# A change to a kernel

A Trainium2 kernel in Tile. Each change is traced through the code before it is run; then its result is given, and at the end why.

## The inputs

From the reference program:

~~~python
kernel_name = 'mk_flamingo_gated_d2_seqx_r8_573f72'
~~~

The reference program's inputs, by name, type and shape:

~~~text
x: float32 [8, 128, 512]
ctx_4096: float32 [8, 128, 512]
mask_BxSxS2_bk0: bool [8, 128, 128]
g_xattn: float32 [2]
g_ffn: float32 [2]
L0_xattn_position_bias: float32 [32, 128, 128]
L0_xattn_ln_weight: float32 [512]
L0_xattn_w_q: float32 [4096, 512]
L0_xattn_w_k: float32 [4096, 512]
L0_xattn_w_v: float32 [4096, 512]
L0_xattn_w_out: float32 [512, 4096]
L0_ffn_qweight: int32 [64, 512]
L0_ffn_qzeros: int32 [4, 64]
L0_ffn_scales: float32 [4, 512]
L0_ffn_bias: float32 [512]
L1_xattn_Wq_w: float32 [512, 512]
L1_xattn_Wq_b: float32 [512]
L1_xattn_Wk_w: float32 [512, 512]
L1_xattn_Wk_b: float32 [512]
L1_xattn_fn_w: float32 [512]
L1_xattn_qn_w: float32 [512]
L1_xattn_kn_w: float32 [512]
L1_ffn_base_W: float32 [512, 512]
L1_ffn_base_b: float32 [512]
L1_ffn_router_W: float32 [15, 512]
L1_ffn_router_b: float32 [15]
L1_ffn_A: float32 [8, 16, 512]
L1_ffn_B: float32 [8, 512, 16]
L1_ffn_expert_map: int32 [15]
~~~

## The kernel

This version passes the check below. Parts that the changes do not touch are left out, as marked.

~~~python
from contextlib import ExitStack, contextmanager
import concourse.bass as bass
import concourse.tile as tile
from concourse import mybir
from concourse.masks import make_identity
from concourse._compat import with_exitstack
F32 = mybir.dt.float32
F32R = mybir.dt.float32r
BF16 = mybir.dt.bfloat16
I32 = mybir.dt.int32
U8 = mybir.dt.uint8
AF = mybir.ActivationFunctionType
ALU = mybir.AluOpType
AX = mybir.AxisListType
P = 128
NB = 8
D = 512
NDC = D // P
H = 32
NP = H // 2
NU = 2 * H
HALF = NB // 2
BY_PAIR = [b for j in range(HALF) for b in (j, j + HALF)]
NR = 15
Q32 = 32
NQ = P // Q32
NE = 8
RANK = 16
MASKED = 1e30
BANKS = {"mm": 3, "sc": 2, "av": 3}
TAGS = {
    "page": 14, "v": 15, "wo": 8, "raw": 7, "kq": 6, "s": 3, "moved": 2, "pT": 2, "bias": 2,
    "pr": 4, "sel": 4,
}
LAG = 3
OUT_LAG = 6
def pipeline(starts):
    starts, running = list(starts), []
    while starts or running:
        if starts:
            running = starts.pop(0)[::-1] + running
        left = []
        for c in running:
            try:
                next(c)
                left.append(c)
            except StopIteration:
                pass
        running = left
@with_exitstack
def kernel_body(
    ctx: ExitStack,
    tc: tile.TileContext,
    x: bass.AP,
    cx: bass.AP,
    ctxT: bass.AP,
    mask: bass.AP,
    g_xattn: bass.AP,
# ... lines 59 to 61 left out
    wq: bass.AP,
    wk: bass.AP,
    wv: bass.AP,
    wo: bass.AP,
# ... lines 66 to 85 left out
):
    ORD = (mybir.EngineType.PE,)
    SC_NAMES = ("k", "h1", "h2", "h3")
    nc = tc.nc
    sb = ctx.enter_context(tc.tile_pool(name="sb", bufs=1))
    small = ctx.enter_context(tc.tile_pool(name="small", bufs=3))
    dram = ctx.enter_context(tc.tile_pool(name="dram", bufs=2, space=bass.MemoryType.DRAM))
    psum = ctx.enter_context(tc.tile_pool(name="psum", bufs=1, space=bass.MemoryType.PSUM))
    def keep(shape, name, dtype=F32):
        return sb.tile(shape, dtype, tag=name, name=name)
    def slot(shape, tag, name, dtype=F32):
        return sb.tile(shape, dtype, tag=tag, name=name, bufs=TAGS[tag])
    def page(shape, name, dtype=F32R):
        return slot(shape, "page", name, dtype)
    def wide_row(tag, name, dtype=F32):
        return slot([P, D], tag, name, dtype)
    def ptile(shape, tag, name):
        return psum.tile(shape, F32, tag=tag, name=name, bufs=BANKS[tag])
    def wide(t):
        return t.bitcast(F32)
    marks = {}
    def mark(name, inst):
        marks[name] = inst.ins
    @contextmanager
    def behind(*names):
        with ExitStack() as stack:
            for name in names:
                stack.enter_context(tc.issue_after(marks[name]))
            yield
    @contextmanager
    def in_order(*engines):
        traced = nc.cur_bb.bb.instructions
        start = len(traced)
        yield
        for engine in engines:
            last = None
            for inst in nc.cur_bb.bb.instructions[start:]:
                if inst.engine == engine:
                    if last is not None:
                        tc.add_manual_dep(
                            inst,
                            last.name,
                            mybir.DependencyInfo(
                                mybir.DependencyClass.NoSync, mybir.DependencyReason.DATA
                            ),
                            reason="in order",
                        )
                    last = inst
    def split(high, low, src, low_engine=None):
        mark("high", nc.scalar.copy(high, src))
        mark("low", (low_engine or nc.vector).tensor_tensor(low, src, wide(high), ALU.subtract))
    def product(out, terms, start=True, stop=True, **more):
        n = len(terms)
        for i, ((lh, ll), (rh, rl)) in enumerate(terms):
            first, last = start and i == 0, stop and i == n - 1
            nc.tensor.matmul(out, lhsT=lh, rhs=rh, start=first, stop=False, **more)
            nc.tensor.matmul(out, lhsT=lh, rhs=rl, start=False, stop=False, **more)
            nc.tensor.matmul(out, lhsT=ll, rhs=rh, start=False, stop=last, **more)
    RIGHT = {"P1": "B11", "P5": "T1", "P6": "T2", "P2": "B21", "P7": "T3", "P4": "T4", "P3": "B22"}
    HK = NDC // 2
    N = HK * P
    def left_parts(a11, a12, a21, a22, more, engine, put):
# ... lines 148 to 164 left out
        yield
    def seven(name, left, right, kept, done, tokens=None):
        shape = [P, HALF * P] if tokens is None else [P, 2, N]
        def times(out, which, start, stop):
            w, t = left[which], right[RIGHT[which]]
            if tokens is None:
                terms = [
                    (
                        (w[:, 0, bass.ts(dc, P)], w[:, 1, bass.ts(dc, P)]),
                        (t[:, 0, dc, :], t[:, 1, dc, :]),
                    )
                    for dc in range(HK)
                ]
                product(out, terms, start, stop, skip_group_check=True)
                return
            for j in range(2):
                cols = bass.ts(2 * tokens + j, P)
                terms = [
                    (
                        (t[:, 0, dc, cols], t[:, 1, dc, cols]),
                        (w[:, 0, bass.ts(dc, N)], w[:, 1, bass.ts(dc, N)]),
                    )
                    for dc in range(HK)
                ]
                product(out[:, j, :], terms, start and j == 0, stop, skip_group_check=True)
        c1 = ptile(shape, "mm", f"c1_{name}")
        times(c1, "P1", True, False)
        c11 = kept(0, 0)
        mark("copy", nc.scalar.copy(c11, c1))
        yield
        c3 = ptile(shape, "av", f"c3_{name}")
        times(c3, "P5", True, False)
        yield
        times(c1, "P6", False, False)
        c12 = kept(0, 1)
        mark("copy", nc.scalar.copy(c12, c1))
        yield
        c2 = ptile(shape, "sc", f"c2_{name}")
        times(c2, "P2", True, True)
        mark("add", nc.vector.tensor_tensor(c11, c2, c11, ALU.add))
        done(0, 0, c11)
        yield
        times(c1, "P7", False, False)
        c22 = kept(1, 1)
        mark("copy", nc.scalar.copy(c22, c1))
        nc.vector.tensor_tensor(c22, c3, c22, ALU.add)
        done(1, 1, c22)
        yield
        times(c1, "P4", False, True)
        c21 = kept(1, 0)
        mark("copy", nc.scalar.copy(c21, c1))
        done(1, 0, c21)
        yield
        times(c3, "P3", False, True)
        nc.vector.tensor_tensor(c12, c3, c12, ALU.add)
        done(0, 1, c12)
        yield
    def run(steps):
        for _ in steps:
            pass
    raws = {}
    def load(key, src, shape=(P, D)):
        t = slot(list(shape), "raw", f"raw_{key}")
        nc.sync.dma_start(out=t, in_=src)
        raws[key] = t
    def load_pair(kind, p):
        if p < NP:
            w = {"wk": wk, "wq": wq}[kind]
            for h in (2 * p, 2 * p + 1):
                load(f"{kind}_{h}", w[:, h])
    LEFT = ("P1", "P5", "P6", "P2", "P7", "P4", "P3")
    def pair_sums(kind, p):
        one, two = (raws.pop(f"{kind}_{h}") for h in (2 * p, 2 * p + 1))
        more = wide_row("raw", f"more_{kind}{p}")
        a11, a12, a21, a22, s1, s2 = (
            t[:, i * N : (i + 1) * N] for t in (one, two, more) for i in range(2)
        )
        nc.vector.tensor_tensor(s1, a21, a22, ALU.add)
        nc.vector.tensor_tensor(s2, s1, a11, ALU.subtract)
        nc.vector.tensor_tensor(a21, a11, a21, ALU.subtract)
        return dict(zip(LEFT, (a11, s1, s2, a12, a21, a22, s1)))
    def pair_parts(kind, p, sums, parts, by_pool=()):
        for which in LEFT:
            t = parts[which] = slot([P, 2, N], "v", f"{kind}{which}_{p}", F32R)
            with behind("copy"):
                split(t[:, 0], t[:, 1], sums[which], nc.gpsimd if which in by_pool else nc.vector)
            if which == "P2":
                nc.vector.tensor_tensor(sums["P3"], sums["P2"], sums["P6"], ALU.subtract)
            yield
    def load_quad(g):
        for i in range(2):
            for j in range(2):
                if g < H // 4:
                    load(f"wv{i}{j}_{g}", wv[:, 2 * g + i, 2 * j : 2 * j + 2])
                else:
                    src = wk1[:, 2 * j : 2 * j + 2, i * N : (i + 1) * N]
                    load(f"wv{i}{j}_{g}", src, (P, 2, N))
    quads = {}
    def quad_parts(g):
        blocks = [raws.pop(f"wv{i}{j}_{g}") for i in range(2) for j in range(2)]
        if g == H // 4:
            for n, t in enumerate(blocks):
                factor = fnw_p[:, n % 2 * 2 : n % 2 * 2 + 2].unsqueeze(2).to_broadcast([P, 2, N])
                nc.gpsimd.tensor_tensor(t, t, factor, ALU.mult)
            blocks = [t.rearrange("p a n -> p (a n)") for t in blocks]
        more = wide_row("raw", f"more_wv{g}")
        parts = quads[g] = {}
        pages = []
        def put(which, src):
            if len(parts) % 2 == 0:
                pages.append(page([P, 2, 2, D], f"wv{which}_{g}"))
            t = pages[-1][:, len(parts) % 2]
            by_vector = g < 2 and len(parts) % 2
            split(t[:, 0], t[:, 1], src, nc.vector if by_vector else nc.gpsimd)
            parts[which] = t
        yield from left_parts(*blocks, more, nc.vector if g < 2 else nc.gpsimd, put)
    wos = {}
    def load_wo(h):
        if h < H:
            load(f"wo_{h}", wo[:, h])
    def split_wo(h):
        t = raws.pop(f"wo_{h}")
        high, low = (wide_row("wo", f"wo_{n}{h}", F32R) for n in "hl")
        split(high, low, t, nc.gpsimd)
        wos[h] = high, low
    biases = {}
    def load_bias(g):
        if g < NP:
            t = slot([P, 2, P], "bias", f"bias_{g}")
            nc.sync.dma_start(out=t, in_=pbias[:, g * 2 : (g + 1) * 2])
            biases[g] = t
    load_pair("wk", 0)
    cx_raw = {}
    for half, dcs in ((0, (0, 1)), (1, (0, 1, 2, 3)), (0, (2, 3))):
        for dc in dcs:
            t = wide_row("wo", f"cxraw{half}{dc}")
            nc.sync.dma_start(out=t, in_=ctxT[:, dc, half * HALF * P : (half + 1) * HALF * P])
            cx_raw[half, dc] = t
    load_pair("wk", 1)
    lnw = wide_row("pT", "lnw")
    nc.sync.dma_start(out=lnw, in_=ln_w.partition_broadcast(P))
    xs = [keep([P, D], f"x{b}") for b in range(NB)]
    for b in BY_PAIR:
        nc.sync.dma_start(out=xs[b], in_=x[b])
    gates_in = keep([P, 4], "gates_in")
    nc.sync.dma_start(out=gates_in[:, 0:2], in_=g_xattn.partition_broadcast(P))
    nc.sync.dma_start(out=gates_in[:, 2:4], in_=g_ffn.partition_broadcast(P))
    mask_u8 = slot([P, NB, P], "moved", "mask_u8", U8)
    nc.sync.dma_start(out=mask_u8, in_=mask.rearrange("b q k -> q b k"))
    load_bias(0)
    ident = keep([P, P], "ident")
    make_identity(nc, ident)
    neghalf = keep([P, NB], "neghalf")
    nc.gpsimd.memset(neghalf, -0.5)
    tg = keep([P, 4], "tg")
    nc.scalar.activation(tg, gates_in, AF.Tanh)
    tgx0, tgx1, tgf0, tgf1 = (tg[:, i : i + 1] for i in range(4))
    def inverse_root(dst, ss, eps):
        nc.gpsimd.tensor_scalar(ss, ss, 1.0 / D, eps, ALU.mult, ALU.add)
        rsqrt(dst, ss)
    def rsqrt(dst, src):
        mark(
            "root", nc.gpsimd.tensor_tensor(dst, src, neghalf[:, : src.shape[1]], ALU.pow)
        )
    def over_free(w, n=P):
        return w.unsqueeze(2).to_broadcast([P, NDC, n])
    stats = keep([P, NB, 8], "stats")
    def normed(b):
        nc.vector.bn_stats(stats[:, b, 2:8], xs[b])
        nc.vector.bn_aggr(stats[:, b, 0:2], stats[:, b, 2:8])
        mean, var, r12 = (stats[:, b, i : i + 1] for i in range(3))
        nc.gpsimd.tensor_scalar(r12, var, 1.0 + 1e-5, 1e-10, ALU.mult, ALU.add)
        rsqrt(r12, r12)
        xq_b = wide_row("wo", f"xq_{b}")
        nc.vector.scalar_tensor_tensor(xq_b, xs[b], mean, lnw, ALU.subtract, ALU.mult)
        mark("xq", nc.scalar.activation(xq_b, xq_b, AF.Copy, scale=r12))
        return xq_b
    def right_pages(name):
        return {n: page([P, 2, HK, HALF * P], f"{name}{n}") for n in RIGHT.values()}
    def context_operands():
        ops = right_pages("cx")
        ops["B12"] = page([P, 2, HK, HALF * P], "cxB12")
        blocks = {
            n: [cx_raw.pop((half, 2 * inner + i)) for i in range(HK)]
            for n, half, inner in (("B11", 0, 0), ("B12", 1, 0), ("B21", 0, 1), ("B22", 1, 1))
        }
        def put(n, i, src):
            o = ops[n]
            split(o[:, 0, i, :], o[:, 1, i, :], src, (nc.gpsimd, nc.vector)[i])
        for n, pair in blocks.items():
            for i, t in enumerate(pair):
                put(n, i, t)
        yield ops
        b11, b12, b21, b22 = blocks.values()
        for n, dst, one, two in (
            ("T1", b11, b12, b11), ("T2", b11, b22, b11), ("T3", b12, b22, b12), ("T4", b21, b21, b11)
        ):
            for i in range(HK):
                nc.vector.tensor_tensor(dst[i], one[i], two[i], ALU.subtract)
                put(n, i, dst[i])
        yield ops
    def query_operands():
        ops = right_pages("xq")
        for j in range(HALF):
            rows = [normed(j), normed(j + HALF)]
            blocks = []
            for half in range(2):
                tp = ptile([P, NDC, P], ("av", "sc")[half], f"tpx_{j}_{half}")
                for dc in range(NDC):
                    nc.tensor.transpose(tp[:, dc, :], rows[half][:, bass.ts(dc, P)], ident)
                blocks += [tp[:, :HK], tp[:, HK:]]
            b11, b21, b12, b22 = blocks
            cols = bass.ts(j, P)
            def high(n, src):
                nc.scalar.copy(ops[n][:, 0, :, cols], src)
            def low(n, src, engine):
                o = ops[n]
                engine.tensor_tensor(o[:, 1, :, cols], src, wide(o[:, 0, :, cols]), ALU.subtract)
            def put(n, src):
                high(n, src)
                low(n, src, nc.gpsimd)
            def block(name):
                return slot([P, HK, P], "wo", f"x{name}_{j}")
# ... lines 388 to 390 left out
            for n, src in straight:
                high(n, src)
            nc.vector.tensor_tensor(t1, b12, first, ALU.subtract)
            nc.vector.tensor_tensor(t2, b22, t1, ALU.subtract)
            nc.vector.tensor_tensor(t4, b21, t2, ALU.subtract)
            for n, src in straight:
                low(n, src, nc.vector)
            yield
            nc.gpsimd.tensor_tensor(t3, t2, first, ALU.subtract)
            put("T1", t1)
            put("T2", t2)
# ... lines 402 to 405 left out
    stored = {
        (kind, p): dram.tile(
            [P, 4, HALF * P], F32, tag=f"{kind}{p}", name=f"{kind}_{p}", bufs=1
        )
        for kind in ("keys", "queries")
        for p in range(NP)
    }
    def project(kind, p, left, right):
        def kept(i, half):
            return slot([P, HALF * P], "kq", f"{kind}{i}{half}_{p}")
        def done(i, half, t):
            nc.sync.dma_start(out=stored[kind, p][:, 2 * i + half], in_=t)
        return seven(f"{kind[0]}{p}", left, right, kept, done)
    def project_plainly(kind, p, left, right):
        banks = {}
        for inner in range(2):
            for half in range(2):
                for i in range(2):
                    if inner == 0:
                        tag = ("mm", "av")[half]
                        banks[i, half] = ptile([P, HALF * P], tag, f"c{i}{half}_{kind[0]}{p}")
                    w, t = left[i], right[f"B{inner + 1}{half + 1}"]
                    terms = [
                        (
                            tuple(part[:, bass.ts(2 * inner + dc, P)] for part in w),
                            (t[:, 0, dc, :], t[:, 1, dc, :]),
                        )
                        for dc in range(HK)
                    ]
                    product(banks[i, half], terms, inner == 0, inner == 1)
        for (i, half), c in banks.items():
            t = slot([P, HALF * P], "kq", f"{kind}{i}{half}_{p}")
            mark("copy", nc.scalar.copy(t, c))
            nc.sync.dma_start(out=stored[kind, p][:, 2 * i + half], in_=t)
    fetched = {}
    def fetch(u):
        if u < NU:
            p, r = divmod(u, 4)
            half, i = divmod(r, 2)
            for kind in ("queries", "keys"):
                t = slot([P, HALF * P], "kq" if u > 2 else "wo", f"{kind[0]}_{u}")
                nc.sync.dma_start(out=t, in_=stored[kind, p][:, 2 * i + half])
                fetched[kind, u] = t
    def residual(i):
        bs = slice(2 * i, 2 * i + 2)
        mean, var = stats[:, bs, 0], stats[:, bs, 1]
        r, m = stats[:, bs, 3], stats[:, bs, 4]
        nc.gpsimd.tensor_scalar_add(r, var, 1e-5)
        rsqrt(r, r)
        nc.vector.tensor_scalar(r, r, tgx0, None, ALU.mult)
        nc.vector.scalar_tensor_tensor(m, mean, -1.0, r, ALU.mult, ALU.mult)
        nc.vector.tensor_scalar_add(r, r, 1.0)
        for b in range(2 * i, 2 * i + 2):
            nc.scalar.activation(
                xs[b], xs[b], AF.Identity, bias=stats[:, b, 4:5], scale=stats[:, b, 3:4]
            )
    def by_block(t):
        return t.rearrange("p b (n k) -> p n b k", k=Q32)
    mneg = keep([P, 2, NQ, HALF, Q32], "mneg", BF16)
    anykey = keep([P, NB], "anykey")
    masked = keep([P, 1], "masked")
    nc.gpsimd.memset(masked, -MASKED)
    def prep_mask():
        for half in range(2):
            bs = slice(half * HALF, (half + 1) * HALF)
            nc.scalar.activation(
                mneg[:, half], by_block(mask_u8[:, bs]), AF.Identity, scale=MASKED, bias=masked
            )
        nc.vector.tensor_reduce(anykey, mask_u8, AX.X, ALU.max)
    values_of, attns, probs = {}, {}, {}
    def value_steps(g, jj):
        def kept(n, half):
            return slot([P, 2, N], "v", f"v{n}{half}{jj}_{g}")
        def done(n, half, t):
            values_of[2 * g + n, half, jj] = t
        return seven(f"v{g}{jj}", quads[g], of_context, kept, done, jj)
    def where(u):
        p, r = divmod(u, 4)
        half, i = divmod(r, 2)
        return 2 * p + i, half
    def add_masks(u):
        h, half = where(u)
        s = slot([P, NQ, HALF, Q32], "s", f"s_{u}")
        bias = biases[h // 2][:, h % 2, :].rearrange("p (n k) -> p n k", k=Q32)
        with behind(*(f"norm{u - 2}",) * (u > 1)):
            nc.gpsimd.tensor_tensor(
                s, mneg[:, half], bias.unsqueeze(2).to_broadcast([P, NQ, HALF, Q32]), ALU.add
            )
        return s
    def scores(u, s):
        _, half = where(u)
        q, k = fetched.pop(("queries", u)), fetched.pop(("keys", u))
        bs = slice(half * HALF, (half + 1) * HALF)
        ps = ptile([P, HALF, P], "sc", f"sc_{u}")
        for j in range(HALF):
            cols = bass.ts(j, P)
            nc.tensor.matmul(ps[:, j, :], lhsT=q[:, cols], rhs=k[:, cols], start=True, stop=True)
        nc.vector.tensor_tensor(s, by_block(ps), s, ALU.add)
        nm = small.tile([P, HALF], F32, tag="nm", name=f"nm_{u}")
        mark(
            "max",
            nc.vector.tensor_reduce(
                nm, s.rearrange("p n b k -> p b n k"), AX.XY, ALU.max, negate=True
            ),
        )
        if u > 1:
            with behind("max"):
                transpose_probs(u - 2)
        sm = small.tile([P, HALF], F32, tag="sm", name=f"sm_{u}")
        for j in range(HALF):
            one = s[:, :, j, :]
            e = nc.scalar.activation(
                one, one, AF.Exp, bias=nm[:, j : j + 1], accum_out=sm[:, j : j + 1]
            )
        mark("exp", e)
        rs = small.tile([P, HALF], F32, tag="rs", name=f"rs_{u}")
        nc.vector.reciprocal(rs, sm)
        mark("rs", nc.vector.tensor_tensor(rs, rs, anykey[:, bs], ALU.mult))
        factors = rs.unsqueeze(1).unsqueeze(3).to_broadcast([P, NQ, HALF, Q32])
        mark(f"norm{u}", nc.gpsimd.tensor_tensor(s, s, factors, ALU.mult))
        probs[u] = s
    def store_probs(u):
        s = probs.pop(u)
        through = dram.tile([P, NQ, HALF * Q32], F32, tag="through", name=f"through_{u}")
        mark("through", nc.sync.dma_start(out=through, in_=s.rearrange("p n b k -> p n (b k)")))
        probs[u] = through
    def move_probs(u):
        moved = slot([P, NQ, HALF, Q32], "moved", f"moved_{u}")
        blocks = probs[u].rearrange("(i q) n f -> n q i f", q=Q32)
        for j in range(NQ):
            nc.sync.dma_start(
                out=moved[bass.ts(j, Q32)].rearrange("p i b k -> p i (b k)"), in_=blocks[j]
            )
        probs[u] = moved
    def transpose_probs(u):
        t = slot([P, HALF, P], "pT", f"pT_{u}")
        nc.vector.transpose(by_block(t), probs[u])
        probs[u] = t
    def attend(u):
        h, half = where(u)
        p, i = divmod(h, 2)
        pT = probs.pop(u)
        if i == 0:
            attns[p, half] = page([P, 2, 2, HALF, P], f"a_{p}_{half}")
        a = attns[p, half][:, i]
        ah, al = a[:, 0], a[:, 1]
        cols = bass.ts(i, P)
        av = ptile([P, HALF, P], "av", f"av_{u}")
        for b in range(HALF):
            v = values_of[p, half, b // 2][:, b % 2, :]
            nc.tensor.matmul(av[:, b, :], lhsT=v[:, cols], rhs=pT[:, b, :], start=True, stop=True)
        mark("a", nc.scalar.copy(ah, av))
        mark("al", nc.vector.tensor_tensor(al, av, wide(ah), ALU.subtract))
    cols_all = keep([P, NB, 60], "cols")
    places = {}
    def col(name, b, n=1):
        if name not in places:
            places[name] = sum(m for _, m in places.values()), n
        at, n = places[name]
        assert at + n <= 60
        return cols_all[:, b, at : at + n]
    def add_to_x(b, ps, factor, then=None):
        out = {} if then is None else {"accum_out": col(f"sum{then}", b)}
        mark(
            "x", nc.vector.scalar_tensor_tensor(xs[b], ps, factor, xs[b], ALU.mult, ALU.add, **out)
        )
    def project_out(p, b):
        half, j = divmod(b, HALF)
        ps = ptile([P, D], "mm", f"pso_{p}_{b}")
        product(
            ps,
            [
                (tuple(attns[p, half][:, i, part, j, :] for part in range(2)), wos[2 * p + i])
                for i in range(2)
            ],
        )
        add_to_x(b, ps, tgx0, "h1" if p == NP - 1 else None)
    rcs = keep([P, NB], "rcs")
    fnw_p, knw, qnw = (keep([P, NDC], n) for n in ("fnw_p", "knw", "qnw"))
    for t, src in ((fnw_p, fn_wp), (knw, kn_wp), (qnw, qn_wp)):
        nc.sync.dma_start(out=t, in_=src)
    def put_away(name, shape):
        return dram.tile(shape, F32, tag=name, name=name, bufs=1)
    NS = (D + NR + 1) // 2
    ffn_kept = [put_away(f"w_ffn{i}", [P, 2, 2, D]) for i in range(2)]
    wq1_kept = [put_away(f"w_q1{i}", [P, 2, 2, D]) for i in range(2)]
    lora_kept = put_away("w_lora", [P, 2, 2, D])
    fn_kept = [put_away(f"w_fn{i}", [P, 2, 2, D]) for i in range(NB // 2)]
    bw_kept = put_away("w_base", [P, NDC * 2 * 2, NS])
    def put_parts(dst, name, src, low_engine=None):
        high, low = (wide_row("wo", f"{name}_{n}", F32R) for n in "hl")
        split(high, low, src, low_engine or nc.gpsimd)
        for i, t in enumerate((high, low)):
            nc.sync.dma_start(out=dst[:, i], in_=wide(t))
    def early():
        fnw = wide_row("pT", "fnw")
        nc.sync.dma_start(out=fnw, in_=fn_w.partition_broadcast(P))
        rw_f = slot([P, NDC, NR + 1], "pT", "rw_f")
        nc.gpsimd.memset(rw_f, 0.0)
        nc.sync.dma_start(out=rw_f[:, :, :NR], in_=router_w)
        def query(dc, t):
            put_parts(wq1_kept[dc // 2][:, dc % 2], f"wq1{dc}", t)
        def base(dc, t):
            high, low = (wide_row("wo", f"bw{dc}_{n}", F32R) for n in "hl")
            split(high, low, t, nc.gpsimd)
            rows = small.tile([P, 2, NR + 1], F32R, tag="rw", name=f"rw{dc}", bufs=1)
            split(rows[:, 0], rows[:, 1], rw_f[:, dc, :])
            for i, t in enumerate((high, low)):
                nc.sync.dma_start(out=bw_kept[:, 4 * dc + i], in_=wide(t)[:, :NS])
                nc.sync.dma_start(out=bw_kept[:, 4 * dc + 2 + i, : D - NS], in_=wide(t)[:, NS:])
                nc.sync.dma_start(out=bw_kept[:, 4 * dc + 2 + i, D - NS :], in_=wide(rows)[:, i])
        def lora(i, t):
            put_parts(lora_kept[:, i], f"lora{i}", t)
        def weigh(b, t):
            r = rcs[:, b : b + 1]
            nc.scalar.activation(wide_row("s", f"junk_cx{b}"), t, AF.Square, accum_out=r)
            nc.vector.tensor_scalar(r, r, 1.0 / D, 1e-6, ALU.mult, ALU.add)
            rsqrt(r, r)
            nc.gpsimd.tensor_tensor(t, t, fnw, ALU.mult)
        def context(b, t):
            put_parts(fn_kept[b // 2][:, b % 2], f"fn{b}", t, nc.vector)
        items = [(query, dc, wq1[:, dc, :]) for dc in range(NDC)]
        items += [(base, dc, base_w[:, dc, :]) for dc in range(NDC)]
        items += [(lora, 0, lora_a.rearrange("p dc r -> p (dc r)")), (lora, 1, lora_b)]
        items += [(context, b, cx[b]) for b in range(NB)]
        loaded = []
        for n in range(len(items) + 3):
            if n < len(items):
                t = wide_row("wo", f"early{n}")
                nc.sync.dma_start(out=t, in_=items[n][2])
                loaded.append(t)
            with later():
                if n > 2:
                    items[n - 3][0](items[n - 3][1], loaded[n - 3])
                if 1 < n < len(items) + 2 and items[n - 2][0] is context:
                    weigh(items[n - 2][1], loaded[n - 2])
            yield
        qw = wide_row("moved", "qw", I32)
        sc = wide_row("s", "scl")
        qz = slot([P, 64], "pT", "qz", I32)
        for half in range(2):
            nc.sync.dma_start(out=qw[bass.ts(half, 64), :], in_=qweight)
            for g in range(4):
                rows = bass.ds(half * 64 + g * 16, 16)
                nc.sync.dma_start(out=qz[rows, :], in_=qzeros[g].partition_broadcast(16))
                nc.sync.dma_start(out=sc[rows, :], in_=scales[g].partition_broadcast(16))
        yield
        zi = slot([P, 64, 8], "wo", "zi", I32)
        for j in range(8):
            nc.vector.tensor_scalar(
                zi[:, :, j], qz, 4 * j, 15, ALU.logical_shift_right, ALU.bitwise_and
            )
        zf = wide_row("s", "zf")
        nc.vector.tensor_scalar_add(zf, zi.rearrange("p c j -> p (c j)"), 1.0)
        w = None
        for jj in range(NDC + 1):
            yield
            with later():
                if w is not None:
                    put_parts(ffn_kept[(jj - 1) // 2][:, (jj - 1) % 2], f"ffn{jj - 1}", w)
                if jj < NDC:
                    wi = wide_row("wo", f"wi_{jj}", I32)
                    for half in range(2):
                        rows = bass.ts(half, 64)
                        nc.vector.tensor_scalar(
                            wi[rows, :],
                            qw[rows, :],
                            4 * (4 * half + jj),
                            15,
# ... lines 675 to 681 left out
    BY_POOL = ("P1", "P2", "P4")
    BEFORE = NP - 2
    order = [("keys", p) for p in range(BEFORE)] + [("queries", p) for p in range(NP)]
    order += [("keys", p) for p in range(BEFORE, NP)]
    def whole_pair(p):
        both = []
        for h in range(2 * p, 2 * p + 2):
            high, low = (wide_row("v", f"wk_{n}{h}", F32R) for n in "hl")
            split(high, low, raws.pop(f"wk_{h}"))
            both.append((high, low))
        return both
    PLAIN = 2
    def later():
        return behind(*(n for n in ("copy", "add") if n in marks))
    left = whole_pair(0)
    making = context_operands()
    of_context = next(making)
    of_rows = query_operands()
    extra = early()
    sums, before = None, iter(())
    def sums_of(n):
        if n < len(order):
            k, q = order[n]
            return pair_sums("w" + k[0], q)
    rows = []
    def keys_and_queries():
        nonlocal left, sums, before
        for n, (kind, p) in enumerate(order):
            if n + 2 < len(order):
                k, q = order[n + 2]
                load_pair("w" + k[0], q)
            if n < PLAIN:
                if n + 1 == PLAIN:
                    following = {}
                    run(pair_parts("wk", n + 1, sums_of(n + 1), following))
                    sums = sums_of(n + 2)
                project_plainly(kind, p, left, of_context)
                left = following if n + 1 == PLAIN else whole_pair(p + 1)
                if n == 0:
                    next(making)
                continue
            following, casts = {}, iter(())
            if n + 1 < len(order):
                k, q = order[n + 1]
                casts = pair_parts("w" + k[0], q, sums, following, BY_POOL if n < BEFORE else ())
            now = project(kind, p, left, of_context if kind == "keys" else rows[-1])
            left = following
            for which in (now, now, before, now, before, now, now):
                next(which, None)
                next(casts, None)
            before = now
            sums = sums_of(n + 2)
            if n == 3:
                with later():
                    prep_mask()
            if n < BEFORE:
                rows.append(next(of_rows))
            if n in (14, 16, 18, 20):
                with later():
                    residual((n - 14) // 2)
            if n >= BEFORE - 1:
                for _ in range(2 - n % 2):
                    next(extra, None)
        run(before)
    with in_order(*ORD):
        keys_and_queries()
    run(extra)
    load_quad(0)
    run(quad_parts(0))
    for u in range(3):
        fetch(u)
    load_wo(0)
    def all_values():
        for g in range(H // 4 + 1):
            more = g < H // 4
            if more:
                load_quad(g + 1)
            yield from value_steps(g, 0)
            following = quad_parts(g + 1) if more else iter(())
            for n, _ in enumerate(value_steps(g, 1)):
                if n % 2 or n == 6:
                    next(following, None)
                    next(following, None)
                yield
    value_work = all_values()
    made = 0
    def make_values(n):
        nonlocal made
        while made < n:
            next(value_work, None)
            made += 1
    def loads(u):
        p, r = divmod(u, 4)
        for n in {1: (3, 4), 2: (5,)}.get(u, (u + 2,) if u > 3 else ()):
            fetch(n)
        if r == 3:
            load_bias(p + 1)
        if r in (0, 1):
            load_wo(2 * p + r)
    def unit(u):
        p, r = divmod(u, 4)
        n = 2 * (u - OUT_LAG)
        goal = 14 + int(1.74 * (u - 2)) if u > 2 else 0
        if n >= 0:
            project_out(*divmod(n, NB))
        make_values((made + goal + 1) // 2)
        if n >= 0:
            project_out(*divmod(n + 1, NB))
        make_values(goal)
        s = add_masks(u)
        if u >= LAG:
            attend(u - LAG)
        scores(u, s)
        store_probs(u)
        with behind("through"):
            loads(u + 1)
        move_probs(u)
        if r in (2, 3):
            with behind("exp"):
                split_wo(2 * p + r - 2)
    make_values(7)
# ... lines 803 to 805 left out
    make_values(14)
    for u in range(2, NU):
        unit(u)
    def load_row(name, src):
        t = wide_row("kq", name)
        nc.sync.dma_start(out=t, in_=src.partition_broadcast(P))
        return t
    def load_small(shape, name, src, dtype=F32):
        t = keep(shape, name, dtype)
        nc.sync.dma_start(out=t, in_=src)
        return t
    bk = load_row("bk", bk1)
# ... lines 818 to 820 left out
    def load_page(name, kept):
        t = page([P, 2, 2, D], name)
        nc.sync.dma_start(out=wide(t), in_=kept)
        return [(t[:, i, 0], t[:, i, 1]) for i in range(2)]
# ... lines 825 to 828 left out
    def transposed(b, name, src):
        tag = "sc" if b % 2 and name in SC_NAMES else "av"
        tp = ptile([P, NDC, P], tag, f"tp{name}_{b}")
        for dc in range(NDC):
            nc.tensor.transpose(tp[:, dc, :], src[:, bass.ts(dc, P)], ident)
        return tp
    def work(b, name, tag, shape=(P, D), dtype=F32):
        return slot(list(shape), tag, f"{name}_{b}", dtype)
    def parts_of(b, name, src):
        t = work(b, name, "page", (P, NDC, 2, P), F32R)
        split(t[:, :, 0, :], t[:, :, 1, :], src)
        return t
# ... lines 841 to 844 left out
        src, dst = xs[b], t
# ... lines 846 to 848 left out
        nc.scalar.activation(dst, src, AF.Identity, bias=negm)
# ... lines 850 to 864 left out
    def add_row(b, row):
        for n in range(2):
            cols = bass.ts(n, D // 2)
            nc.gpsimd.tensor_tensor(xs[b][:, cols], xs[b][:, cols], row[:, cols], ALU.add)
    def dense(b, name, hT, ws):
        ps = ptile([P, D], "mm", f"ps{name}_{b}")
        product(ps, [((hT[:, dc, 0, :], hT[:, dc, 1, :]), ws[dc]) for dc in range(NDC)])
        return ps
    def inverse_rms(b, name, src):
        junk = work(b, f"junk{name}", "raw")
        ss = col(f"ss{name}", b)
        mark("rms", nc.scalar.activation(junk, src, AF.Square, accum_out=ss))
        r = col(f"ir{name}", b)
        inverse_root(r, ss, 1e-6)
        return r
    kTs = [page([P, NDC, HALF, P], f"kT{i}", F32) for i in range(2)]
    fns = {}
    def keys(b):
        half, j = divmod(b, HALF)
        k = work(b, "k", "v")
# ... lines 885 to 903 left out
    def values(b):
        if b % 2 == 0:
            fns[b], fns[b + 1] = load_page(f"fn{b}", fn_kept[b // 2])
    def ffn0(b):
        hT, _, rg = yield from layernorm(b, "h1", tgf0)
        with behind("root"):
            add_row(b, bias0)
        ps = dense(b, "f0", hT, w_ffn)
        add_to_x(b, ps, rg, "h2")
        with behind("x"):
            values(b)
        yield
    def xattn1(b):
        half, j = divmod(b, HALF)
        hT, rh, _ = yield from layernorm(b, "h2")
# ... lines 919 to 928 left out
        sc = ptile([P, P], "sc", f"s1_{b}")
# ... lines 930 to 949 left out
        tp = ptile([P, P], "av", f"tpp1_{b}")
# ... lines 951 to 958 left out
        av = ptile([P, D], "mm", f"av1_{b}")
# ... lines 960 to 963 left out
    def ffn1(b):
# ... lines 965 to 967 left out
        def base(i):
            ps = ptile([P, NS], "mm", f"o{i}_{b}")
            product(
                ps,
                [
                    (
                        (hT[:, dc, 0, :], hT[:, dc, 1, :]),
                        bw[dc, i],
                    )
                    for dc in range(NDC)
                ],
            )
            cols = slice(i * NS, min(D, (i + 1) * NS))
            n = cols.stop - cols.start
            nc.vector.scalar_tensor_tensor(
                o[:, cols], ps[:, :n], rg, o[:, cols], ALU.mult, ALU.add
            )
            return ps
# ... lines 986 to 988 left out
        p, left = pr[:, 0, :], pr[:, 1, :]
# ... lines 990 to 1005 left out
        hp = ptile([P, 2, P], "sc", f"la_{b}")
# ... lines 1007 to 1021 left out
        tp = ptile([P, P], "av", f"tps_{b}")
# ... lines 1023 to 1026 left out
        def weigh():
            we = ptile([P, P], "av", f"we_{b}")
            nc.tensor.matmul(we, lhsT=onehot, rhs=selT, start=True, stop=True)
            nc.vector.scalar_tensor_tensor(hw, we, 2.0, hw, ALU.mult, ALU.mult)
            split(hws[:, 0, :], hws[:, 1, :], hw)
            base(0)
        weighing[b] = weigh
# ... lines 1034 to 1036 left out
        yield
        ps = ptile([P, D], "mm", f"lb_{b}")
        product(ps, [((hws[:, 0, :], hws[:, 1, :]), lora[1])])
        nc.vector.scalar_tensor_tensor(o, ps, tgf1, o, ALU.mult, ALU.add)
        nc.sync.dma_start(out=out[b], in_=o)
        yield
    w_ffn = sum((load_page(f"wf{i}", ffn_kept[i]) for i in range(2)), [])
    wq1_p, bw, lora = [], {}, []
    rb = keep([P, NR], "rb")
    onehot = slot([P, NE * RANK], "bias", "onehot")[:NR]
    def query_weights():
        for i in range(2):
            wq1_p.extend(load_page(f"wq1{i}", wq1_kept[i]))
        yield
    def ffn1_weights():
        per = 7
        for i in range(0, NDC * 4, per):
            n = min(per, NDC * 4 - i)
            t = page([P, per, NS], f"bw{i}")
            nc.sync.dma_start(out=wide(t)[:, :n], in_=bw_kept[:, i : i + n])
            for c in range(i, i + n):
                bw.setdefault((c // 4, c // 2 % 2), []).append(t[:, c - i])
        lora.extend(load_page("lora", lora_kept))
        nc.sync.dma_start(out=rb, in_=router_b.partition_broadcast(P))
        em_i = load_small([NR, 1], "em_i", expert_map.unsqueeze(1), I32)
        em_f = keep([NR, 1], "em_f")
        nc.vector.tensor_copy(em_f, em_i)
        e_i = work(0, "e_i", "v", (P, NE, RANK), I32)[:NR]
        nc.gpsimd.iota(e_i, pattern=[[1, NE], [0, RANK]], base=0, channel_multiplier=0)
        nc.vector.tensor_copy(onehot, e_i.rearrange("n e r -> n (e r)"))
        nc.vector.tensor_scalar(onehot, onehot, em_f, None, ALU.is_equal)
        yield
    def ending():
        outs = iter(range(2 * (NU - OUT_LAG), NP * NB))
        def project(n):
            for _ in range(n):
                project_out(*divmod(next(outs), NB))
        project(4)
        attend(NU - 3)
        project(1)
        yield
        project(3)
        with behind("x"):
            transpose_probs(NU - 2)
        make_values(14 * (H // 4 + 1) - 3)
        attend(NU - 2)
        yield
        make_values(14 * (H // 4 + 1))
        transpose_probs(NU - 1)
        yield
        attend(NU - 1)
        project(4)
        yield
    key, ffn, att, last = ([s(b) for b in range(NB)] for s in (keys, ffn0, xattn1, ffn1))
    starts = [[ending()], ffn[:1], ffn[1:2], ffn[2:3], [ffn[3], key[0]]]
    starts += [[ffn[b], key[b - 3]] for b in range(4, NB)]
    starts += [[att[0], key[5]], [att[1], key[6]], [att[2], key[7]]] + [[c] for c in att[3:] + last]
    starts[6].append(query_weights())
    starts[12].append(ffn1_weights())
    with in_order(*ORD):
        pipeline(starts)
def kernel(**inputs):
    import numpy as _np
    import concourse.bacc as _bacc
    import concourse.tile as _tile
    from concourse import mybir as _mybir
    from concourse.bass_utils import run_bass_kernel_spmd as _run
    a = {k: _np.asarray(v) for k, v in inputs.items()}
    def rows(w):
        return w.T.reshape(NDC, P, -1).transpose(1, 0, 2)
    def heads(w, n):
        return w.reshape(n, -1, NDC, P).transpose(3, 0, 2, 1)
    def column(v):
        return v.reshape(NDC, P).T
# ... lines 1111 to 1146 left out
    for name, v in laid.items():
        v = _np.ascontiguousarray(v)
        arrays[f"in_{name}_dram"] = v
        args.append(
            nc.dram_tensor(
# ... lines 1152 to 1154 left out
    args.append(nc.dram_tensor("out_0_dram", (NB, P, D), F32, kind="ExternalOutput").ap())
# ... lines 1156 to 1160 left out
~~~

## The check

Each version is built for the chip and then run in the instruction-level simulator with its race detector on. The run must end, and the outputs must be finite and agree with the reference within bounds. A version can fail by a data race, a semaphore race, a deadlock, NaN or inf, wrong values, a read of memory that it has not written, or a refusal by the build. The simulator fills memory that was never written with NaN and refuses most reads of bytes that still belong to an earlier tile. Tile gives a tile its slot at its first write; tiles of one tag take their slots in the order in which the code first writes them, while other ready work may be reordered; a deadlock over slots is found when the kernel is built.

## Change 1, to the kernel above

~~~diff
--- before.py
+++ after.py
@@ -32,8 +32,10 @@
     "page": 14, "v": 15, "wo": 8, "raw": 7, "kq": 6, "s": 3, "moved": 2, "pT": 2, "bias": 2,
     "pr": 4, "sel": 4,
 }
-LAG = 3
+LAG = 4
 OUT_LAG = 6
+FIRST = 6
+WARMING = 7
 def pipeline(starts):
     starts, running = list(starts), []
     while starts or running:
@@ -225,7 +227,7 @@
     raws = {}
     def load(key, src, shape=(P, D)):
         t = slot(list(shape), "raw", f"raw_{key}")
-        nc.sync.dma_start(out=t, in_=src)
+        mark("load", nc.sync.dma_start(out=t, in_=src))
         raws[key] = t
     def load_pair(kind, p):
         if p < NP:
@@ -293,13 +295,15 @@
             t = slot([P, 2, P], "bias", f"bias_{g}")
             nc.sync.dma_start(out=t, in_=pbias[:, g * 2 : (g + 1) * 2])
             biases[g] = t
-    load_pair("wk", 0)
     cx_raw = {}
-    for half, dcs in ((0, (0, 1)), (1, (0, 1, 2, 3)), (0, (2, 3))):
-        for dc in dcs:
-            t = wide_row("wo", f"cxraw{half}{dc}")
-            nc.sync.dma_start(out=t, in_=ctxT[:, dc, half * HALF * P : (half + 1) * HALF * P])
-            cx_raw[half, dc] = t
+    for inner in range(2):
+        for half in range(2):
+            if inner == 0:
+                load(f"wk_{half}", wk[:, half])
+            for dc in range(inner * HK, inner * HK + HK):
+                t = wide_row("wo", f"cxraw{half}{dc}")
+                nc.sync.dma_start(out=t, in_=ctxT[:, dc, half * HALF * P : (half + 1) * HALF * P])
+                cx_raw[half, dc] = t
     load_pair("wk", 1)
     lnw = wide_row("pT", "lnw")
     nc.sync.dma_start(out=lnw, in_=ln_w.partition_broadcast(P))
@@ -314,6 +318,9 @@
     load_bias(0)
     ident = keep([P, P], "ident")
     make_identity(nc, ident)
+    idle = ptile([P, P], "av", "idle")
+    for _ in range(WARMING):
+        nc.tensor.matmul(idle, lhsT=ident, rhs=ident, start=True, stop=True)
     neghalf = keep([P, NB], "neghalf")
     nc.gpsimd.memset(neghalf, -0.5)
     tg = keep([P, 4], "tg")
@@ -350,7 +357,8 @@
         }
         def put(n, i, src):
             o = ops[n]
-            split(o[:, 0, i, :], o[:, 1, i, :], src, (nc.gpsimd, nc.vector)[i])
+            by_pool = i == 0 and n != "B11"
+            split(o[:, 0, i, :], o[:, 1, i, :], src, nc.gpsimd if by_pool else nc.vector)
         for n, pair in blocks.items():
             for i, t in enumerate(pair):
                 put(n, i, t)
@@ -414,7 +422,8 @@
         def kept(i, half):
             return slot([P, HALF * P], "kq", f"{kind}{i}{half}_{p}")
         def done(i, half, t):
-            nc.sync.dma_start(out=stored[kind, p][:, 2 * i + half], in_=t)
+            with behind("load"):
+                nc.sync.dma_start(out=stored[kind, p][:, 2 * i + half], in_=t)
         return seven(f"{kind[0]}{p}", left, right, kept, done)
     def project_plainly(kind, p, left, right):
         banks = {}
@@ -442,8 +451,13 @@
         if u < NU:
             p, r = divmod(u, 4)
             half, i = divmod(r, 2)
-            for kind in ("queries", "keys"):
-                t = slot([P, HALF * P], "kq" if u > 2 else "wo", f"{kind[0]}_{u}")
+            if u < FIRST and u % 2 == 0:
+                fetched["page"] = page([P, 2, 2, D], f"first_{u}", F32)
+            for n, kind in enumerate(("queries", "keys")):
+                if u < FIRST:
+                    t = fetched["page"][:, u % 2, n, :]
+                else:
+                    t = slot([P, HALF * P], "kq", f"{kind[0]}_{u}")
                 nc.sync.dma_start(out=t, in_=stored[kind, p][:, 2 * i + half])
                 fetched[kind, u] = t
     def residual(i):
@@ -508,9 +522,9 @@
                 nm, s.rearrange("p n b k -> p b n k"), AX.XY, ALU.max, negate=True
             ),
         )
-        if u > 1:
+        if u > 2:
             with behind("max"):
-                transpose_probs(u - 2)
+                transpose_probs(u - 3)
         sm = small.tile([P, HALF], F32, tag="sm", name=f"sm_{u}")
         for j in range(HALF):
             one = s[:, :, j, :]
@@ -591,7 +605,7 @@
     wq1_kept = [put_away(f"w_q1{i}", [P, 2, 2, D]) for i in range(2)]
     lora_kept = put_away("w_lora", [P, 2, 2, D])
     fn_kept = [put_away(f"w_fn{i}", [P, 2, 2, D]) for i in range(NB // 2)]
-    bw_kept = put_away("w_base", [P, NDC * 2 * 2, NS])
+    bw_kept = put_away("w_base", [P, NDC, 2, 2 * NS])
     def put_parts(dst, name, src, low_engine=None):
         high, low = (wide_row("wo", f"{name}_{n}", F32R) for n in "hl")
         split(high, low, src, low_engine or nc.gpsimd)
@@ -603,17 +617,14 @@
         rw_f = slot([P, NDC, NR + 1], "pT", "rw_f")
         nc.gpsimd.memset(rw_f, 0.0)
         nc.sync.dma_start(out=rw_f[:, :, :NR], in_=router_w)
+        rows = small.tile([P, NDC, 2, NR + 1], F32R, tag="rw", name="rw", bufs=1)
+        with later():
+            split(rows[:, :, 0], rows[:, :, 1], rw_f)
+        nc.sync.dma_start(out=bw_kept[:, :, :, D:], in_=wide(rows))
         def query(dc, t):
             put_parts(wq1_kept[dc // 2][:, dc % 2], f"wq1{dc}", t)
         def base(dc, t):
-            high, low = (wide_row("wo", f"bw{dc}_{n}", F32R) for n in "hl")
-            split(high, low, t, nc.gpsimd)
-            rows = small.tile([P, 2, NR + 1], F32R, tag="rw", name=f"rw{dc}", bufs=1)
-            split(rows[:, 0], rows[:, 1], rw_f[:, dc, :])
-            for i, t in enumerate((high, low)):
-                nc.sync.dma_start(out=bw_kept[:, 4 * dc + i], in_=wide(t)[:, :NS])
-                nc.sync.dma_start(out=bw_kept[:, 4 * dc + 2 + i, : D - NS], in_=wide(t)[:, NS:])
-                nc.sync.dma_start(out=bw_kept[:, 4 * dc + 2 + i, D - NS :], in_=wide(rows)[:, i])
+            put_parts(bw_kept[:, dc, :, :D], f"bw{dc}", t)
         def lora(i, t):
             put_parts(lora_kept[:, i], f"lora{i}", t)
         def weigh(b, t):
@@ -645,10 +656,11 @@
         qz = slot([P, 64], "pT", "qz", I32)
         for half in range(2):
             nc.sync.dma_start(out=qw[bass.ts(half, 64), :], in_=qweight)
-            for g in range(4):
-                rows = bass.ds(half * 64 + g * 16, 16)
-                nc.sync.dma_start(out=qz[rows, :], in_=qzeros[g].partition_broadcast(16))
-                nc.sync.dma_start(out=sc[rows, :], in_=scales[g].partition_broadcast(16))
+            for t, src in ((qz, qzeros), (sc, scales)):
+                nc.sync.dma_start(
+                    out=t[bass.ts(half, 64), :],
+                    in_=src.unsqueeze(1).to_broadcast([4, 16, src.shape[1]]),
+                )
         yield
         zi = slot([P, 64, 8], "wo", "zi", I32)
         for j in range(8):
@@ -706,11 +718,10 @@
     rows = []
     def keys_and_queries():
         nonlocal left, sums, before
-        for n, (kind, p) in enumerate(order):
-            if n + 2 < len(order):
-                k, q = order[n + 2]
-                load_pair("w" + k[0], q)
+        for n, (kind, p) in enumerate(order[:-1]):
             if n < PLAIN:
+                if n + 2 < len(order):
+                    load_pair("w" + order[n + 2][0][0], order[n + 2][1])
                 if n + 1 == PLAIN:
                     following = {}
                     run(pair_parts("wk", n + 1, sums_of(n + 1), following))
@@ -720,15 +731,19 @@
                 if n == 0:
                     next(making)
                 continue
-            following, casts = {}, iter(())
-            if n + 1 < len(order):
-                k, q = order[n + 1]
-                casts = pair_parts("w" + k[0], q, sums, following, BY_POOL if n < BEFORE else ())
+            following = {}
+            k, q = order[n + 1]
+            casts = pair_parts("w" + k[0], q, sums, following, BY_POOL if n < BEFORE else ())
             now = project(kind, p, left, of_context if kind == "keys" else rows[-1])
             left = following
-            for which in (now, now, before, now, before, now, now):
+            for i, which in enumerate((now, now, before, now, before, now, now)):
                 next(which, None)
                 next(casts, None)
+                if i == 0:
+                    if n + 2 < len(order):
+                        load_pair("w" + order[n + 2][0][0], order[n + 2][1])
+                    else:
+                        load_quad(0)
             before = now
             sums = sums_of(n + 2)
             if n == 3:
@@ -742,15 +757,15 @@
             if n >= BEFORE - 1:
                 for _ in range(2 - n % 2):
                     next(extra, None)
+        for u in range(FIRST):
+            fetch(u)
         run(before)
+        run(extra)
+        run(quad_parts(0))
     with in_order(*ORD):
         keys_and_queries()
-    run(extra)
-    load_quad(0)
-    run(quad_parts(0))
-    for u in range(3):
-        fetch(u)
     load_wo(0)
+    last_keys = project(*order[-1], left, of_context)
     def all_values():
         for g in range(H // 4 + 1):
             more = g < H // 4
@@ -772,8 +787,10 @@
             made += 1
     def loads(u):
         p, r = divmod(u, 4)
-        for n in {1: (3, 4), 2: (5,)}.get(u, (u + 2,) if u > 3 else ()):
-            fetch(n)
+        if u > FIRST:
+            fetch(u + 2)
+        elif FIRST - 4 < u < FIRST:
+            fetch(u + 3)
         if r == 3:
             load_bias(p + 1)
         if r in (0, 1):
@@ -781,16 +798,18 @@
     def unit(u):
         p, r = divmod(u, 4)
         n = 2 * (u - OUT_LAG)
-        goal = 14 + int(1.74 * (u - 2)) if u > 2 else 0
+        goal = 14 + int(1.74 * (u - 3)) if u > 3 else 0
         if n >= 0:
             project_out(*divmod(n, NB))
         make_values((made + goal + 1) // 2)
+        if u >= LAG:
+            attend(u - LAG)
         if n >= 0:
             project_out(*divmod(n + 1, NB))
         make_values(goal)
         s = add_masks(u)
-        if u >= LAG:
-            attend(u - LAG)
+        for _ in range({0: 2, 1: 2, 2: 1, 3: 1, 4: 1}.get(u, 0)):
+            next(last_keys)
         scores(u, s)
         store_probs(u)
         with behind("through"):
@@ -1049,13 +1068,11 @@
             wq1_p.extend(load_page(f"wq1{i}", wq1_kept[i]))
         yield
     def ffn1_weights():
-        per = 7
-        for i in range(0, NDC * 4, per):
-            n = min(per, NDC * 4 - i)
-            t = page([P, per, NS], f"bw{i}")
-            nc.sync.dma_start(out=wide(t)[:, :n], in_=bw_kept[:, i : i + n])
-            for c in range(i, i + n):
-                bw.setdefault((c // 4, c // 2 % 2), []).append(t[:, c - i])
+        for dc in range(NDC):
+            t = page([P, 2, 2, NS], f"bw{dc}")
+            nc.sync.dma_start(out=wide(t).rearrange("p a h n -> p a (h n)"), in_=bw_kept[:, dc])
+            for half in range(2):
+                bw[dc, half] = [t[:, part, half] for part in range(2)]
         lora.extend(load_page("lora", lora_kept))
         nc.sync.dma_start(out=rb, in_=router_b.partition_broadcast(P))
         em_i = load_small([NR, 1], "em_i", expert_map.unsqueeze(1), I32)
@@ -1071,11 +1088,14 @@
         def project(n):
             for _ in range(n):
                 project_out(*divmod(next(outs), NB))
+        project(2)
+        attend(NU - 4)
+        with behind("x"):
+            transpose_probs(NU - 3)
+        project(2)
+        attend(NU - 3)
+        yield
         project(4)
-        attend(NU - 3)
-        project(1)
-        yield
-        project(3)
         with behind("x"):
             transpose_probs(NU - 2)
         make_values(14 * (H // 4 + 1) - 3)
~~~

### Trace

1. Hunks in order.
   - Constants: `LAG` 4, `FIRST` 6, `WARMING` 7.
   - `load` marks its DMA. The opening loads are interleaved.
   - `idle` (tag `av`) takes seven matmuls.
   - `put` in the context operands changes the low-part engine.
   - `project.done` stores behind "load".
   - `fetch` puts u < 6 in three `page` tiles.
   - `scores` transposes u-3.
   - `bw_kept` becomes [P, 4, 2, 528]; the router rows are split once.
   - `qz`/`sc` load by one broadcast DMA per half.
   - `keys_and_queries` stops one entry early and moves the loads, fetches and quad 0 inside. The final keys become `last_keys`, stepped in units 0 to 4.
   - `loads` and `unit` get new schedules. `ffn1_weights` reads the new layout.
   - `ending` is re-sequenced; `starts` and `pipeline` are unchanged.

2. `idle`: `make_identity(nc, ident)` precedes the matmuls. [128,128] F32 is 512 bytes, inside one 2 KiB bank. Every matmul has `start=True`, and nobody reads the result. The bank sum stays 3+2+3 = 8. Closed.

3. Interleaved loads: inner 0 loads `wk_0`, then cx (0,0),(0,1), `wk_1`, then (1,0),(1,1); inner 1 loads the other four. All eight `cx_raw` keys exist, using all eight `wo` slots as before. `whole_pair(0)` finds both `wk_` keys.

4. Does the store behind "load" create a cycle? The last marked load at step i==0 of trip n is pair n+2. Raw then holds three tiles of sums for n+1 plus two loads, 5 of 7. At n = 30 it holds three plus `load_quad(0)`'s four, 7 of 7. None of these loads needs the store, so there is no loop.

5. `bw_kept`: NS = (512+16)/2 = 264, width 528. `put_parts(bw_kept[:, dc, :, :D]...)` writes columns 0 to 511 of both parts, and `bw_kept[:, :, :, D:]` takes the 16 router columns from `rows` [P,4,2,16]. Reading [P,2,2,264] per dc gives `t[:, part, half]`: half 0 is columns 0–263, half 1 is 264–527. That matches `base(i)`. The tile is 1056 words against a 2048-word page. Closed.

6. `qz`: rows 16g+k of each half receive source row g, as in the old loop. The destination is [64, n] while the source is [4,16,n]; counts agree at 64n. Whether the builder accepts the differing ranks is not settled by printed lines, and the verdict does not rest on it.

7. `last_keys` and pages: `order[:-1]` ends at n = 30 with `left` holding the parts of ("keys", 15). Seven `v` slots stay held; value group 0 adds eight, giving 15 of 15. Steps in units 0 to 4 are 2+2+1+1+1 = 7, so every store is traced, long before pair 15 is fetched for units 60 to 63. Pages: cx 7, first 3, quad 0 4 = 14. Quad 1 needs four: quad 0's four come free by value step 14, and `first_0` after scores(1). No cycle.

8. Fetches: u = 0..5 early; `loads(3)`, `loads(4)`, `loads(5)` give 6, 7, 8; `loads(6)` none; `loads(7)` gives 9. Every unit is fetched once.

9. Do two `moved` slots survive transposing u-3? `moved_{u-1}` needs the slot of `moved_{u-3}`, freed by `transpose_probs(u - 3)` in unit u. That transpose needs `max` of u, which does not need `moved_{u-1}`. Move u-2 waits for the transpose in unit u-1. The moves run late without a loop. `pT`: attend(u-4) precedes transpose(u-3), so two slots suffice.

10. Values before attend: pair 2g, half 1 needs 14g+14 steps at u = 8g+6. For g = 7, u = 62: goal = 14+int(1.74·59) = 116, previous 114, midpoint (114+116+1)//2 = 115, need 112. For u = 60, midpoint 112, need 109. Early, u = 4 has 14 or more, need 11. Closed.

11. Project-out inside units: n = 2(u-6). Pair p half 0 starts at u = 4p+6, with its attends at 4p+4 and 4p+5; half 1 starts at 4p+8, with attends at 4p+6 and 4p+7. Closed.

12. `ending`: `outs` runs 116..127, i.e. pair 14 b 4..7, then pair 15 b 0..7. The counts 2+2+4+4 = 12 are right. Round 1 now emits 116..119, attends 60 and 61, then yields. The old round 1 also did `project(1)`, item 120 = pair 15, b 0. That is now the first item of the new `project(4)`, after the yield.

13. Does anything consume b 0 in between? `running = starts.pop(0)[::-1] + running` puts newcomers first. Round 2 is [ffn[0], ending], so `ffn0(0)` takes its first step before `ending` resumes. That step enters `layernorm(b, "h1", tgf0)`, whose printed lines are `src, dst = xs[b], t` and an Identity activation with `bias=negm`. In the old code `add_to_x(b, ps, tgx0, "h1" ...)` for pair 15, b 0 had already written `xs[0]` and `sumh1`.

14. Could dependency tracking repair the order? Dependencies come from traced access order. A read traced before the write becomes a write-after-read, so `xs[0]` is normalised without pair 15's contribution. The sum column `col("sumh1", 0)` is produced only by that `accum_out`; `cols_all` has no memset in the printed lines. A read of it in that step meets bytes nobody wrote.

15. Do the other blocks escape? ffn[1] enters in round 3, after round 2's `project(4)` writes b 0..3. ffn[2] and ffn[3] follow. b 4..7 are written in round 4, and ffn[4] enters in round 6. Only b 0 is exposed.

16. Part of `layernorm` is left out, so a leading yield there cannot be excluded. The old `project(1)` just before the yield fits a first step that needs b 0.

17. Weighing: slots, banks, fetches and value counts close. The firm suspicion is block 0 in the ending: its layer norm is traced one step before its final addition and sum. The sum column would be read unwritten, which is met before the stale `xs[0]` can show as wrong values. A failure by unwritten read is forecast; wrong values or a build complaint are the alternatives.

Verdict before the run: it reads memory that it has not written, or goes out of bounds (chance of passing: 17 in 100).

### Result

The version read memory that it had not written, or went out of bounds.

~~~text
RuntimeError: Attempt to read data for sbuf tensor cols_169 (id: 37) accessed memory that's uninitialized
~~~

## Trying a fix

Steps 12 to 14 found this fault: `cols_169` is likely the tile of `keep([P, NB, 60], "cols")`, whose column `sumh1` of block 0 is written only by item 120, `project_out(15, 0)`. The repair must trace that item before the first `yield` of `ending`.

~~~diff
--- before.py
+++ after.py
@@ -1095,6 +1095,7 @@
         project(2)
         attend(NU - 3)
-        yield
-        project(4)
+        project(1)
+        yield
+        project(3)
         with behind("x"):
             transpose_probs(NU - 2)
~~~

Item 120 now follows `attend(NU - 3)` and precedes the first step of `ffn0(0)`; items 121 to 123 precede that of `ffn0(1)`. The total stays 2+2+1+3+4 = 12. Item 120 waits for `a_15_0`, which may wait for the page of `a_14_1`, freed by item 119 earlier in the order of TensorE, so no loop arises. A later fault that the stopped run hid is the main risk. Chance of passing: 85 in 100.

The patched version passed the check.

The run confirms that tracing item 120 before the first `yield` of `ending` removes the unwritten read, and that no hidden fault stops the check; it does not show which page `a_15_0` took, and the patched version was not run on a chip. The patch cures the fault. It gives up only the later place of that one item; the rest of the change's new `ending` stays.

## Why change 1 failed

Tile orders accesses as they are traced, so a read traced ahead of its only printed write gets no wait for it. The order of tracing comes from `pipeline`, which puts newcomers first (`starts.pop(0)[::-1] + running`). Before the change, `project(1)` ahead of the first `yield` protected block 0. A chip would be harmed too (not run): by the code, block 0's norm would take a sum not yet written and, unless a `yield` in the left-out part of `layernorm` comes before its activation, an `xs[0]` without pair 15.

The trace in hindsight. Steps 12 to 14 decide the case, and they hold. Steps 13 and 16 rested on the left-out part of `layernorm`; the message names only the tile, and together with the patched version, which moves item 120 alone, it bears out that the first step reads the column. The build got past the broadcast loads left open in step 6, and the patched version, which keeps them, passed.

To carry over. When work is moved across a `yield` in generators stepped by a shared scheduler, list which generator runs next and check that each read, accumulator columns included, is still traced after every write that it needs.
